# A change to a kernel

A Trainium2 kernel in raw Bass. Each change is traced through the code before it is run; then its result is given, and at the end why.

## The inputs

The reference program's inputs, by name, type and shape:

~~~text
L0_attn_x: float32 [8, 512, 128]
L0_attn_Wq: float32 [128, 128]
L0_attn_bq: float32 [128]
L0_attn_Wk: float32 [128, 128]
L0_attn_bk: float32 [128]
L0_attn_Wv: float32 [128, 128]
L0_attn_bv: float32 [128]
L0_attn_Wo: float32 [128, 128]
L0_attn_bo: float32 [128]
L0_attn_head_mask: float32 [16]
L0_ffn_Wfc_s: float32 [128, 512]
L0_ffn_bfc_s: float32 [512]
L0_ffn_Wproj_s: float32 [512, 128]
L0_ffn_bproj_s: float32 [128]
L0_ffn_Wr: float32 [128, 8]
L0_ffn_Wfc: float32 [8, 128, 512]
L0_ffn_bfc: float32 [8, 512]
L0_ffn_Wproj: float32 [8, 512, 128]
L0_ffn_bproj: float32 [8, 128]
~~~

## The kernel

This version passes the check below. Parts that the changes do not touch are left out, as marked.

~~~python
import struct
import concourse.bass as bass
from concourse import mybir
from contextlib import ExitStack
B, S, C = 8, 512, 128
H, D = 16, 8
J = 4
HG = H // J
P = 128
NT = S // P
PARTS = 3
PR = PARTS * D
# ... lines 13 to 16 left out
E, F = 8, 512
NE = E + 1
FC = F // P
EPS = 1e-5
TWO_MINUS_ONES = struct.unpack("f", struct.pack("I", 0xBF80BF80))[0]
NG = B * HG
K2 = 2
NC = NT * K2
TR = 128
TH = TR // P
TILES = K2 * B * S // TR + E - 1
REGION = B * S + TR
ROW = C + 1
DEEP = 4
EARLY = 4
RING = 8
TABLE = -(-TILES // RING) * RING
# ... lines 34 to 36 left out
def block_kernel(nc, x, WqT, WkT, WvT, WoT, bq, bk, bv, bo, head_mask, W1, b1, W2, b2, Wr, ident, iota8,
                 tri, region_at, row_ids, dump_ids, thresholds, tri8, tile_ids, tile_slots, region_row, out):
    f32, bf16, u32 = mybir.dt.float32, mybir.dt.bfloat16, mybir.dt.uint32
# ... lines 40 to 45 left out
    with ctx:
        def sb(name, shape, dt=f32):
            return ctx.enter_context(nc.sbuf_tensor(name, shape, dt))
        def sem(name):
            return ctx.enter_context(nc.semaphore(name))
        wq_sb, wk_sb, wv_sb = sb("wq_sb", [P, C]), sb("wk_sb", [P, C]), sb("wv_sb", [P, C])
        wo_sb = sb("wo_sb", [P, C])
        bq_sb, bk_sb = sb("bq_sb", [P, 1]), sb("bk_sb", [P, 1])
        bv_sb, bo_sb = sb("bv_sb", [P, C]), sb("bo_sb", [P, C])
        mask_sb = sb("mask_sb", [P, 1])
        w1_sb, b1_sb = sb("w1_sb", [P, NE, F]), sb("b1_sb", [P, NE, FC])
        w2_sb = sb("w2_sb", [P, NE, FC, C])
        b2_sb = sb("b2_sb", [P, NE, C])
        wr_sb = sb("wr_sb", [P, E])
        id_sb, id_bf = sb("id_sb", [P, P]), sb("id_bf", [P, P], bf16)
        iota_sb = sb("iota_sb", [P, E])
        neg_half, e_const = sb("neg_half", [P, B * NT]), sb("e_const", [P, B * NT])
        x_sb = sb("x_sb", [P, B * NT, C])
        stats = sb("stats", [P, B * NT, 6])
        mean, mean_d = sb("mean", [P, B * NT]), sb("mean_d", [P, B * NT])
        dev, mean_d2 = sb("dev", [P, B * NT]), sb("mean_d2", [P, B * NT])
        quarter, mean_d2q = sb("quarter", [P, NT]), sb("mean_d2q", [P, NT])
        neg_mean, neg_shift = sb("neg_mean", [P, NT]), sb("neg_shift", [P, NT])
        var_eps, rstd = sb("var_eps", [P, B * NT]), sb("rstd", [P, B * NT])
        xn = sb("xn", [P, 2, NT, C])
# ... lines 71 to 77 stand in the diff
        v_op = sb("v_op", [P, HG, NT, J, 32])
        mx = sb("mx", [P, 2, J * NT])
        mx_parts = sb("mx_parts", [P, P], bf16)
        mxT = sb("mxT", [SHIFTS * J * NT, 2, P], bf16)
        probs = sb("probs", [P, NT, J, S])
        o_t = sb("o_t", [P, S // 32, 32])
        o_rec = sb("o_rec", [P, S // 32, 2])
        o_all = sb("o_all", [P, S // 32, HG, D])
        o_sb = sb("o_sb", [P, S])
        logits, top8 = sb("logits", [P, NT, E]), sb("top8", [P, NT, 8])
# ... lines 88 to 90 left out
        l_diff, l_exp = sb("l_diff", [P, B * NT]), sb("l_exp", [P, B * NT])
        l_sum, top_p = sb("l_sum", [P, B * NT]), sb("top_p", [P, K2, B * NT])
        ids_sb = sb("ids_sb", [P, B * NT, K2], u32)
# ... lines 94 to 102 left out
        slot_u = sb("slot_u", [P, NC], u32)
# ... lines 104 to 113 left out
        parts = probs.rearrange("p i j s -> p (i j s)").bitcast(bf16)[:, 0:DEEP * 2 * PARTS * S]
        parts = parts.rearrange("p (u w k s) -> p u w k s", u=DEEP, w=2, k=PARTS)
        at = [0]
        def place(rows, *shape):
            n, lo = 1, at[0]
            for d in shape:
# ... lines 120 to 126 stand in the diff
        past_n = place(1, TABLE, E).rearrange("p (t e) -> p t e", t=TABLE)
        yT_tile = xn.rearrange("p a n c -> p (a n c)")[:, 0:2 * TR].rearrange("p (a t) -> p a t", a=2)
        r_tile = rest.rearrange("p a w s -> p (a w s)")[:, 0:TQ * TH * C].rearrange("p (a h c) -> p a h c", a=TQ, h=TH)
        w1_cur = qk32.rearrange("p a w f -> p (a w) f")
        w2_cur = [op.rearrange("p j s -> p (j s)").bitcast(f32)[:, F * n:F * (n + 1)].rearrange("p (c n) -> p c n", c=FC)
                  for op in k_op[0:TQ // 2] for n in range(2)]
        hid = probs[:, 0:2, :, :]
        hid_tile = probs[:, 0, :, :].rearrange("p c s -> p (c s)")[:, 0:2 * FC * TR].rearrange("p (a c t) -> p a c t", a=2, c=FC)
        r_at = [probs[:, 2:4, :, :].rearrange("p x y s -> p (x y s)")[:, NT * K2 * C * n:NT * K2 * C * (n + 1)] for n in range(B // 2)]
        r_at += [op.rearrange("p j s -> p (j s)").bitcast(f32) for op in q_op]
        r_seq = [at.rearrange("p (n k c) -> p n k c", n=NT, k=K2) for at in r_at]
        y_tile = probs[:, 2, :, :].rearrange("p y s -> p (y s)")[:, 0:RING * TH * ROW].rearrange("p (u h c) -> p u h c", u=RING, h=TH)
        ps = ctx.enter_context(nc.psum_tensor("ps", [P, 8, 512], f32))
        s_w1st, s_wom = sem("first_weights_loaded"), sem("wo_masked")
# ... lines 141 to 146 stand in the diff
        s_qk32, s_hi, s_rest = sem("qk32_ready"), sem("first_parts_ready"), sem("rest_ready")
        s_mid, s_lo, s_v, s_scr = sem("second_parts_ready"), sem("third_parts_ready"), sem("v_stored"), [sem(f"scratch_stored{u}") for u in range(DEEP)]
        s_ld = [sem(f"qk_op_loaded{g}") for g in range(HG)]
        s_sh = [sem(f"shift_rows_loaded{g}") for g in range(HG)]
        s_sa, s_max = sem("row_scores_in_psum"), sem("row_maxima_taken")
        s_ms, s_msp, s_mxTp, s_mxT = sem("max_split_steps"), sem("max_parts_ready"), sem("mxT_in_psum"), sem("mxT_ready")
        s_sb, s_exp = sem("key_scores_in_psum"), sem("probs_ready")
        s_vop, s_pv = sem("v_op_ready"), sem("pv_key_tiles_done")
        s_ot, s_orec, s_onrm, s_o = sem("o_transposed"), sem("o_reciprocal"), sem("o_normalised"), sem("o_ready")
        s_xbo, s_ap, s_x2 = sem("x_plus_bias"), sem("attention_projected"), sem("x2_ready")
        s_y, s_yTp, s_yT = sem("y_rows_ready"), sem("yT_in_psum"), sem("yT_ready")
        s_lgp, s_rt, s_gd, s_ge = sem("logits_in_psum"), sem("router_steps"), sem("logit_differences"), sem("logit_exps")
        s_fillrows, s_sl, s_yn, s_bn = sem("filling_rows_set"), sem("slot_sums"), sem("y_ready"), sem("ln2_begun")
        s_l2, s_scale, s_nb = sem("ln2_steps"), sem("ln2_scales_ready"), sem("ln2_normalising")
        s_lgc, s_ch, s_rkc = sem("logits_copied"), sem("experts_chosen"), sem("ranks_copied")
        s_sum, s_at = sem("count_folds"), sem("slot_folds")
        s_rk, s_slot, s_tab = sem("ranks_in_psum"), sem("slots_ready"), sem("table_steps")
        s_put, s_fill, s_route = sem("slots_written"), sem("filling_written"), sem("routing_constants")
        s_up, s_gelu, s_dn, s_mix = sem("shared_up_in_psum"), sem("shared_hidden_ready"), sem("shared_down_in_psum"), sem("shared_added")
        s_yl = [sem(f"y_tile_loaded{u}") for u in range(RING)]
        s_tT, s_tyT, s_tup, s_th = sem("tile_T_in_psum"), sem("tile_yT_ready"), sem("tile_up_in_psum"), sem("tile_hidden_ready")
        s_tdn, s_w1c, s_w2c, s_rid = sem("tile_down_in_psum"), sem("tile_w1_ready"), sem("tile_w2_ready"), sem("tile_row_ids")
        s_rt2, s_res = sem("tile_result_ready"), [sem(f"results_written{u}") for u in range(TQ)]
        s_rl, s_gate, s_b2s, s_fin = [sem(f"results_loaded{u}") for u in range(B)], sem("gate_steps"), sem("shared_bias_added"), sem("combined")
        s_partp, s_finp = sem("pool_combine_steps"), sem("combined_by_pool")
        s_part, s_cn, s_cntp = sem("first_choice_added"), sem("slot_steps"), sem("counts_in_psum")
        s_go, s_out = sem("scatter_steps"), sem("stored")
        def wait(eng, s, n):
            if not (isinstance(n, int) and n <= 0):
                eng.wait_ge(s, n)
# ... lines 177 to 187 left out
        N_WFFN = 2 * NE + 2
# ... lines 189 to 192 left out
        UP0, DN0 = 0, 4
        BK_TT, BK_TU, BK_TD = 0, 2, 6
        BK_S, BK_A, BK_O, BK_M = 0, 2, 6, 7
# ... lines 196 to 203 left out
        R, Q = 4, 2
        def e_tile(b, i):
            return b * NT + i
        def key_banks(b, hg):
            return J if isinstance(b, int) and b == B - 1 and hg >= HG - 2 else 2
        N_MAT = 4
        L2 = 9
        N_PAD = 5 + HG
# ... lines 212 to 217 stand in the diff
        @block.sync
        def _(sp):
            by_tile = x.rearrange("(n p) c -> p n c", p=P)
            first, others = TILE_PARTS
            sp.dma_start(x_sb[:, first, :], by_tile[:, first, :]).then_inc(s_x[0], 16)
            for dst, src in ((id_sb, ident), (wq_sb, WqT), (wk_sb, WkT)):
                sp.dma_start(dst[:, :], src).then_inc(s_w1st, 16)
            for dst, src in ((bq_sb, bq), (bk_sb, bk)):
                sp.dma_start(dst[:, :], src.rearrange("(c o) -> c o", o=1)).then_inc(s_w1st, 16)
            sp.dma_start(wv_sb[:, :], WvT).then_inc(s_w1st, 16)
            sp.dma_start(x_sb[:, others, :], by_tile[:, others, :]).then_inc(s_x[1], 16)
# ... lines 229 to 233 left out
            for j in range(J):
                src = WoT.rearrange("(g j d) n -> j g d n", g=HG, j=J)[j]
                sp.dma_start(wo_sb[32 * j:32 * j + 32, :], src).then_inc(s_wo, 16)
# ... lines 237 to 239 left out
            sp.dma_start(ids_sb[:, :, :], row_ids.rearrange("(n p) k -> p n k", p=P)).then_inc(s_route, 16)
# ... lines 241 to 345 left out
        def _(pool):
# ... lines 347 to 349 left out
            def ln1_rstd(n):
                some = slice(2 * NT * n, 2 * NT * (n + 1))
# ... lines 352 to 390 left out
            def ln2_scales(b):
                some, n = slice(0, NT), b * L2
                even, odd = stats[:, some, 0:3], stats[:, some, 3:6]
                pool.wait_ge(s_st, (B // 2) * 7 + b + 1)
                wait(pool, s_yn, b)
                nc.gpsimd.tensor_tensor(mean_d[:, some], even[:, :, 1], odd[:, :, 1], ALU.subtract).then_inc(s_l2, 1)
                nc.gpsimd.tensor_tensor(mean[:, some], even[:, :, 1], odd[:, :, 1], ALU.add).then_inc(s_l2, 1)
                nc.gpsimd.tensor_tensor(dev[:, some], even[:, :, 2], odd[:, :, 2], ALU.add).then_inc(s_l2, 1)
                pool.wait_ge(s_l2, n + 3)
                nc.gpsimd.tensor_tensor(mean_d2[:, some], mean_d[:, some], mean_d[:, some], ALU.mult).then_inc(s_l2, 1)
                nc.gpsimd.tensor_scalar(neg_mean[:, :], mean[:, some], -0.5, None, ALU.mult).then_inc(s_l2, 1)
                nc.gpsimd.tensor_scalar(dev[:, some], dev[:, some], 1.0 / C, EPS, ALU.mult, ALU.add).then_inc(s_l2, 1)
                pool.wait_ge(s_l2, n + 6)
                nc.gpsimd.tensor_tensor(mean_d2q[:, :], mean_d2[:, some], quarter[:, :], ALU.mult).then_inc(s_l2, 1)
                pool.wait_ge(s_l2, n + 7)
                nc.gpsimd.tensor_tensor(var_eps[:, some], mean_d2q[:, :], dev[:, some], ALU.add).then_inc(s_l2, 1)
                pool.wait_ge(s_l2, n + 8)
                nc.gpsimd.tensor_tensor(rstd[:, some], var_eps[:, some], neg_half[:, some], ALU.pow).then_inc(s_l2, 1)
                pool.wait_ge(s_l2, n + 9)
# ... lines 410 to 419 stand in the diff
                m = mx[:, g % 2, :]
                pool.wait_ge(s_max, (g + 1) * (J * NT // 2))
                wait(pool, s_mxTp, g)
                nc.gpsimd.tensor_copy(mx_parts[:, 0:J * NT], m).then_inc(s_ms, 1)
# ... lines 424 to 431 stand in the diff
                pool.wait_ge(s_apc, b + 1)
                sl = x_sb[:, b * NT:(b + 1) * NT, :]
                nc.gpsimd.tensor_tensor(sl, sl, projected[:, :].rearrange("p (n c) -> p n c", c=C), ALU.add).then_inc(s_x2, 1)
            def count_rows(b):
                pool.wait_ge(s_ch, b + 1)
                nc.gpsimd.tensor_tensor(sum4[:, :, :], chosen[:, 0:NC // 2, :], chosen[:, NC // 2:NC, :], ALU.add).then_inc(s_sum, 1)
                nc.gpsimd.tensor_tensor(l_diff[:, b * NT:(b + 1) * NT], top8[:, :, 1], top8[:, :, 0], ALU.subtract).then_inc(s_gd, 1)
                pool.wait_ge(s_sum, 2 * b + 1)
                nc.gpsimd.tensor_tensor(sum2[:, :, :], sum4[:, 0:2, :], sum4[:, 2:4, :], ALU.add).then_inc(s_sum, 1)
                pool.wait_ge(s_sum, 2 * b + 2)
                pool.wait_ge(s_cn, (b + 1) * Q)
                nc.gpsimd.tensor_tensor(seq_n[:, :], sum2[:, 0, :], sum2[:, 1, :], ALU.add).then_inc(s_cn, 1)
            def find_slots(b):
                pool.wait_ge(s_cn, (b + 1) * Q + 1)
                pool.wait_ge(s_rk, b + 1)
                nc.gpsimd.tensor_tensor(run_bf[:, :], run_bf[:, :], seq_n[:, :], ALU.add).then_inc(s_cn, 1)
                pool.wait_ge(s_rkc, b + 1)
                nc.gpsimd.tensor_tensor(at_f[:, :, :], at_f[:, :, :], chosen[:, :, :], ALU.mult).then_inc(s_at, 1)
                pool.wait_ge(s_at, 4 * b + 1)
                nc.gpsimd.tensor_tensor(at4[:, :, :], at_f[:, :, 0:E // 2], at_f[:, :, E // 2:E], ALU.add).then_inc(s_at, 1)
                pool.wait_ge(s_at, 4 * b + 2)
                nc.gpsimd.tensor_tensor(at2[:, :, :], at4[:, :, 0:2], at4[:, :, 2:4], ALU.add).then_inc(s_at, 1)
# ... lines 454 to 459 stand in the diff
                    pool.wait_ge(s_y, b + 1)
# ... lines 461 to 467 stand in the diff
            pool.wait_ge(s_wo, 16 * J)
            pool.wait_ge(s_w, 16 * N_W)
            nc.gpsimd.tensor_scalar(wo_sb[:, :], wo_sb[:, :], mask_sb[:, 0:1], None, ALU.mult).then_inc(s_wom, 1)
            pool.wait_ge(s_xn, B)
            with pool.Fori(0, B) as b:
                sl = x_sb[:, bass.ds(b * NT, NT), :]
                nc.gpsimd.tensor_tensor(sl, sl, bo_sb[:, :].unsqueeze(1).to_broadcast([P, NT, C]), ALU.add).then_inc(s_xbo, 1)
            pool.wait_ge(s_route, 16 * N_ROUTE)
            nc.gpsimd.tensor_copy(fill_sb[:, :, :, C:ROW].bitcast(u32), dump_sb[:, 0:E, :, :]).then_inc(s_fillrows, 1)
# ... lines 477 to 479 left out
            def gather_and_route(b):
                g, last = b * HG, b == B - 1
                max_split(g + 1)
                for n in range(NC):
                    if n == NC // 2:
# ... lines 485 to 487 left out
                    if n == NC - 1 and b > 0:
                        residual(b - 1)
                    if b > 1:
# ... lines 491 to 496 stand in the diff
                    y_row_ids(b - 1)
                if not last:
# ... lines 499 to 501 left out
                if b > 0:
                    count_rows(b - 1)
# ... lines 504 to 511 stand in the diff
            pool.wait_ge(s_gd, B)
            nc.gpsimd.tensor_tensor(l_exp[:, :], e_const[:, :], l_diff[:, :], ALU.pow).then_inc(s_ge, 1)
            def put_results(t, v):
                pool.wait_ge(s_rt2, t + 1)
                pool.sem_inc(s_go, 1)
# ... lines 517 to 525 left out
            pool.wait_ge(s_mix, EARLY)
            for n, b in enumerate(BY_POOL):
                some, r = slice(NT * b, NT * (b + 1)), r_seq[b]
                gates = top_p[:, :, some].rearrange("p k n -> p n k").unsqueeze(3).to_broadcast([P, NT, K2, C])
                pool.wait_ge(s_rl[b], 16)
                nc.gpsimd.tensor_tensor(r, r, gates, ALU.mult).then_inc(s_partp, 1)
                pool.wait_ge(s_partp, 2 * n + 1)
                nc.gpsimd.tensor_tensor(r[:, :, 0, :], r[:, :, 0, :], r[:, :, 1, :], ALU.add).then_inc(s_partp, 1)
                pool.wait_ge(s_partp, 2 * n + 2)
                nc.gpsimd.tensor_tensor(x_sb[:, some, :], x_sb[:, some, :], r[:, :, 0, :], ALU.add).then_inc(s_finp, 1)
        @block.scalar
        def _(act):
            act.wait_ge(s_w1st, 16 * N_W1ST)
            def copy_xnT(b, par):
                act.wait_ge(s_xnTp, b + 1)
                wait(act, s_vp, b - 1)
                nc.scalar.activation(xnT[:, par, :], ps[:, par, :], ACT.Copy).then_inc(s_xnT, 1)
            def first_parts(b, par, u, it):
                for w, (ready, bias) in enumerate(((s_qp, bq_sb), (s_kp, bk_sb))):
                    act.wait_ge(ready, b + 1)
                    wait(act, s_rest, 2 * (b - 2) + w + 1)
                    nc.scalar.activation(qk32[:, par, w, :], ps[:, 2 + 2 * w + par, :], ACT.Identity,
                                         bias=bias[:, 0:1]).then_inc(s_qk32, 1)
                    act.wait_ge(s_qk32, 2 * b + w + 1)
                    wait(act, s_scr[u], it * (16 * N_SCR))
                    nc.scalar.activation(parts[:, u, w, 0, :], qk32[:, par, w, :], ACT.Copy).then_inc(s_hi, 1)
            def second_parts(b, par, u):
                for w in range(2):
                    act.wait_ge(s_rest, 2 * b + w + 1)
                    nc.scalar.activation(parts[:, u, w, 1, :], rest[:, par, w, :], ACT.Copy).then_inc(s_mid, 1)
            def split(b, par, u, it):
                first_parts(b, par, u, it)
                if b + 1 in XNT_ACT:
                    copy_xnT(b + 1, 1 - par)
                if not (isinstance(b, int) and b == 0):
                    second_parts(b - 1, 1 - par, (u - 1) % DEEP)
            for u in range(DEEP):
                split(u, u % 2, u, 0)
            for u in range(DEEP):
                split(B - DEEP + u, u % 2, u, 1)
            second_parts(B - 1, 1, DEEP - 1)
# ... lines 567 to 578 stand in the diff
                act.wait_ge(s_vop, (b + 1) * HG)
                nc.scalar.activation(yT[:, b, :], ps[:, BK_M, :], ACT.Copy).then_inc(s_yT, 1)
            def copy_logits(b):
                act.wait_ge(s_lgp, b + 1)
                wait(act, s_rt, b * R)
                nc.scalar.activation(logits[:, :, :], ps[:, BK_M, 0:NT * E].rearrange("p (n e) -> p n e", e=E), ACT.Copy).then_inc(s_lgc, 1)
            def copy_ranks(b):
                act.wait_ge(s_rk, b + 1)
                wait(act, s_slot, b)
                nc.scalar.activation(at_f[:, :, :], ps[:, BK_M, 0:NC * E].rearrange("p (c e) -> p c e", e=E), ACT.Copy).then_inc(s_rkc, 1)
            def copy_projection(b):
                act.wait_ge(s_ap, b + 1)
                wait(act, s_x2, b)
                nc.scalar.activation(projected[:, :], ps[:, BK_M, :], ACT.Copy).then_inc(s_apc, 1)
            def max_out(b, hg):
# ... lines 594 to 599 left out
                nc.scalar.activation(mxT[:, hg % 2, :], ps[0:SHIFTS * J * NT, BK_M, 0:P], ACT.Copy).then_inc(s_mxT, 1)
            max_out(0, 0)
            def exps(b):
                first, last_b = isinstance(b, int) and b == 0, isinstance(b, int) and b == B - 1
                for hg in range(HG):
                    g = b * HG + hg
                    for i in range(NT):
                        wait(act, s_pv, (g - 1) * NT + i + 1)
                        for j in range(J):
# ... lines 609 to 621 left out
                                copy_yT(b - 1)
                            if step == LOGITS_STEP and not first:
                                copy_logits(b - 1)
# ... lines 625 to 647 stand in the diff
                for c in range(FC):
                    if c % 2 == 0:
                        act.wait_ge(s_tup, t * (FC // 2) + c // 2 + 1)
                    if c == 0:
                        wait(act, s_tdn, t - 1)
                    nc.scalar.activation(hid_tile[:, par, c, :], ps[:, BK_TU + 2 * par + c // 2, TR * (c % 2):TR * (c % 2 + 1)],
                                         ACT.Gelu_apprx_tanh, bias=b1_cur[:, v, c:c + 1]).then_inc(s_th, 1)
# ... lines 655 to 665 left out
        def _(dve):
            nc.vector.memset(mx_parts[:, :], 0.0).then_inc(s_idbf, 1)
            def moments(some, steps, at, part):
                even, odd = stats[:, some, 0:3], stats[:, some, 3:6]
                if part == 0:
                    dve.wait_ge(steps, at)
                    nc.vector.tensor_tensor(mean_d[:, some], even[:, :, 1], odd[:, :, 1], ALU.subtract).then_inc(steps, 1)
                    nc.vector.tensor_tensor(mean[:, some], even[:, :, 1], odd[:, :, 1], ALU.add).then_inc(steps, 1)
                    nc.vector.tensor_tensor(dev[:, some], even[:, :, 2], odd[:, :, 2], ALU.add).then_inc(steps, 1)
                elif part == 1:
                    dve.wait_ge(steps, at + 3)
                    nc.vector.tensor_tensor(mean_d2[:, some], mean_d[:, some], mean_d[:, some], ALU.mult).then_inc(steps, 1)
                    nc.vector.tensor_scalar(mean[:, some], mean[:, some], 0.5, None, ALU.mult).then_inc(steps, 1)
                    nc.vector.tensor_scalar(dev[:, some], dev[:, some], 1.0 / C, EPS, ALU.mult, ALU.add).then_inc(steps, 1)
                else:
                    dve.wait_ge(steps, at + 6)
                    nc.vector.scalar_tensor_tensor(out=var_eps[:, some], in0=mean_d2[:, some], scalar=0.25, in1=dev[:, some],
                                                   op0=ALU.mult, op1=ALU.add).then_inc(s_ve, 1)
            def ln1(n):
                some = slice(2 * NT * n, 2 * NT * (n + 1))
# ... lines 686 to 689 left out
                last.then_inc(s_st, 1)
# ... lines 691 to 738 left out
            def out_norm(b, pair, step):
# ... lines 740 to 748 left out
                elif step == 2:
# ... lines 750 to 752 left out
                    nc.vector.tensor_tensor(o_all[:, :, 2 * pair:2 * pair + 2, :], both[:, :, :, 1:1 + D],
                                            o_rec[:, :, :].unsqueeze(3).to_broadcast([P, S // 32, 2, D]),
                                            ALU.mult).then_inc(s_onrm, 1)
                elif pair == 1:
                    dve.wait_ge(s_onrm, n + 1)
                    wait(dve, s_ap, b)
                    nc.vector.transpose(o_sb[:, :], o_all[:, :, :, :].rearrange("p a g d -> p (a g d)")).then_inc(s_o, 1)
            def residual(b):
# ... lines 761 to 763 left out
                nc.vector.tensor_tensor(sl, ps[:, BK_M, :].rearrange("p (n c) -> p n c", c=C), sl, ALU.add).then_inc(s_x2, 1)
            def ln2_stats(b, half):
                if half == 0:
                    dve.wait_ge(s_x2, b + 1)
                    dve.sem_inc(s_bn, 1)
                for i in range(NT // 2 * half, NT // 2 * (half + 1)):
                    last = nc.vector.bn_stats(stats[:, i, :], x_sb[:, e_tile(b, i), :])
                if half == 1:
                    last.then_inc(s_st, 1)
            def copy_logits(b):
                dve.wait_ge(s_lgp, b + 1)
                nc.vector.tensor_copy(logits[:, :, :], ps[:, BK_M, 0:NT * E].rearrange("p (n e) -> p n e", e=E)).then_inc(s_lgc, 1)
            def router_step(b, step):
                half = slice(NT // 2 * (step % 2), NT // 2 * (step % 2 + 1))
                if step < 2:
                    if step == 0:
                        dve.wait_ge(s_lgc, b + 1)
                        wait(dve, s_gd, b)
                    dve.sem_inc(s_bn, 1)
# ... lines 783 to 790 left out
                else:
# ... lines 792 to 794 left out
                    nc.vector.tensor_tensor(chosen[:, :, :].rearrange("p (n k) e -> p n k e", k=K2),
                                            iota_sb[:, :].unsqueeze(1).unsqueeze(1).to_broadcast([P, NT, K2, E]),
                                            top_i[:, :, 0:K2].unsqueeze(3).to_broadcast([P, NT, K2, E]),
                                            ALU.is_equal).then_inc(s_ch, 1)
            def slot_step(b, step):
                if step == 0:
                    dve.wait_ge(s_rk, b + 1)
                    nc.vector.tensor_tensor(at_f[:, :, :], ps[:, BK_M, 0:NC * E].rearrange("p (c e) -> p c e", e=E),
# ... lines 803 to 808 stand in the diff
                if step == 0:
                    dve.wait_ge(s_ch, b + 1)
                    dve.wait_ge(s_cn, (b + 1) * Q)
                    nc.vector.reduce_sum(seq_n[:, :], chosen[:, :, :].rearrange("p c e -> p e c"), AX.X).then_inc(s_cn, 1)
                else:
                    dve.wait_ge(s_cn, (b + 1) * Q + 1)
                    dve.wait_ge(s_sl, 1)
                    nc.vector.tensor_tensor(run_bf[:, :], run_bf[:, :], seq_n[:, :], ALU.add).then_inc(s_cn, 1)
# ... lines 817 to 821 left out
            nc.vector.tensor_copy(tri_bf[:, :], tri_f[:, :]).then_inc(s_tab, 1)
            nc.vector.tensor_copy(reg_bf[:, :], reg_f[:, :]).then_inc(s_tab, 1)
            nc.vector.memset(ones_bf[:, :], 1.0).then_inc(s_tab, 1)
            nc.vector.memset(tab_e[:, :], 0).then_inc(s_tab, 1)
            nc.vector.memset(run_bf[:, :], 0.0).then_inc(s_cn, Q)
            dve.wait_ge(s_tab, N_MAT)
# ... lines 828 to 844 left out
                                router_step(b - 1, ROUTER_PAIRS.index(p))
            sequences(attend)
# ... lines 847 to 867 stand in the diff
            n_thr = B * S // TR
            dve.wait_ge(s_cntp, 1)
            step(1, nc.vector.tensor_copy(cnt[:, :], ps[0:1, BK_M, 0:E]))
            step(2, nc.vector.tensor_tensor(pad_row[:, :], cnt[:, :], regr_sb[:, :], ALU.add))
            step(3, nc.vector.tensor_tensor(over[:, :, :], cnt[:, :].unsqueeze(2).to_broadcast([1, E, n_thr]),
                                            thr_sb[:, :].unsqueeze(1).to_broadcast([1, E, n_thr]), ALU.is_gt))
# ... lines 874 to 876 left out
            step(7, nc.vector.tensor_tensor(past[:, :, :], tid_sb[:, :].unsqueeze(2).to_broadcast([1, TABLE, E]),
                                            tile_end[:, :].unsqueeze(1).to_broadcast([1, TABLE, E]), ALU.is_ge))
            nc.vector.reduce_sum(t_exp[:, :], past[:, :, :], AX.X).then_inc(s_tab, 1)
            step(9, nc.vector.tensor_tensor(past_n[:, :, :], past[:, :, :], n_tiles[:, :].unsqueeze(1).to_broadcast([1, TABLE, E]), ALU.mult))
            nc.vector.tensor_scalar(tab_e[:, 1:1 + TABLE], t_exp[:, :], float(E - 1), None, ALU.min).then_inc(s_tab, 1)
            step(11, nc.vector.reduce_sum(t_first[:, :], past_n[:, :, :], AX.X))
            step(12, nc.vector.scalar_tensor_tensor(out=t_row[:, :], in0=t_first[:, :], scalar=-float(TR), in1=tslot_sb[:, :],
# ... lines 884 to 894 stand in the diff
                dve.load(expert_regs[half], tab_e[0:1, bass.ds(it * RING + HALF * half, HALF + AHEAD)])
            def expert(u, tile):
                return dve.snap(expert_regs[u // HALF][u % HALF + tile + 1], min_val=0, max_val=E - 1)
            def copy_w1(v, e):
                nc.vector.tensor_copy(w1_cur[:, v, :], w1_sb[:, e, :])
                nc.vector.tensor_copy(b1_cur[:, v, :], b1_sb[:, e, :]).then_inc(s_w1c, 1)
            def copy_w2(v, e):
                nc.vector.tensor_copy(w2_cur[v], w2_sb[:, e, :, :]).then_inc(s_w2c, 1)
            def tile_yT(t, par):
                dve.wait_ge(s_tT, t + 1)
                wait(dve, s_tup, (t - 1) * (FC // 2))
                nc.vector.tensor_copy(yT_tile[:, par, :], ps[:, BK_TT + par, 0:TR]).then_inc(s_tyT, 1)
            def tile_result(t, v, before, u, e):
                wait(dve, s_res[v], before * (16 * TH))
                nc.vector.tensor_copy(row_id[:, v, :], y_tile[:, u, :, C].bitcast(u32)).then_inc(s_rid, 1)
                dve.wait_ge(s_tdn, t + 1)
                nc.vector.tensor_tensor(r_tile[:, v, :, :], ps[:, BK_TD + v % 2, 0:TH * C].rearrange("p (h c) -> p h c", c=C),
                                        b2_sb[:, bass.ds(e, 1), :].to_broadcast([P, TH, C]), ALU.add).then_inc(s_rt2, 1)
            def tile_step(it, u):
# ... lines 914 to 922 left out
                if left > 4:
                    dve.wait_ge(s_th, (t + 1) * FC)
# ... lines 925 to 929 left out
            load_half(0, 0)
            for v in range(TQ):
# ... lines 932 to 939 stand in the diff
                for u in range(RING):
                    tile_step(it, u)
            for t in range(TABLE - RING, TILES):
                tile_step(TABLE // RING - 1, t % RING)
# ... lines 944 to 946 left out
            nc.vector.tensor_scalar(l_sum[:, :], l_exp[:, :], 1.0, None, ALU.add).then_inc(s_gate, 1)
# ... lines 948 to 950 left out
            nc.vector.tensor_tensor(top_p[:, 1, :], l_exp[:, :], top_p[:, 0, :], ALU.mult).then_inc(s_gate, 1)
            dve.wait_ge(s_gate, 3)
            def combine(b, n):
                if b < EARLY or ORDER.index(("shared", b)) < ORDER.index(("routed", b)):
                    dve.wait_ge(s_mix, b + 1)
# ... lines 956 to 972 left out
        def _(pe):
# ... lines 974 to 980 left out
            def project(b, par):
                pe.wait_ge(s_xnT, b + 1)
                wait(pe, s_qk32, 2 * (b - 1))
                nc.tensor.matmul(ps[:, 2 + par, :], wq_sb[:, :], xnT[:, par, :], start=True, stop=True).then_inc(s_qp, 1)
                nc.tensor.matmul(ps[:, 4 + par, :], wk_sb[:, :], xnT[:, par, :], start=True, stop=True).then_inc(s_kp, 1)
# ... lines 986 to 1044 left out
            def max_rows(b, hg):
# ... lines 1046 to 1054 left out
                nc.tensor.matmul(ps[0:SHIFTS * J * NT, BK_M, 0:P], mx_parts[:, 0:SHIFTS * J * NT], id_bf[:, :],
                                 start=True, stop=True).then_inc(s_mxTp, 1)
            def project_out(b, i):
                if i == 0:
                    pe.wait_ge(s_wom, 1)
                    pe.wait_ge(s_o, b + 1)
                    last_b = isinstance(b, int) and b == B - 1
# ... lines 1062 to 1068 stand in the diff
                    last.then_inc(s_ap, 1)
            def transpose_y(b):
# ... lines 1071 to 1081 stand in the diff
                for i in range(NT):
                    last = nc.tensor.matmul(ps[:, BK_M, E * i:E * (i + 1)], yT[:, b, P * i:P * (i + 1)], wr_sb[:, :],
                                            start=True, stop=True)
# ... lines 1085 to 1109 left out
            pe.wait_ge(s_tab, N_MAT)
# ... lines 1111 to 1140 left out
                            if hg == 3 and s == RANKS_AT:
                                ranks(b - 1)
            sequences(attend)
# ... lines 1144 to 1186 stand in the diff
                pe.wait_ge(s_yl[u % RING], (it + u // RING + 1) * 16)
                wait(pe, s_tyT, t - 1)
                for h in range(TH):
                    last = nc.tensor.transpose(ps[:, BK_TT + par, P * h:P * (h + 1)], y_tile[:, u % RING, h, 0:C], id_sb[:, :])
                last.then_inc(s_tT, 1)
            def tile_up(t, v):
                par = v % 2
                pe.wait_ge(s_tyT, t + 1)
                pe.wait_ge(s_w1c, t + 1)
                for c in range(FC):
                    if c % 2 == 0:
                        wait(pe, s_th, (t - 2) * FC + c + 2)
# ... lines 1199 to 1202 left out
            def tile_down(t, v):
                par = v % 2
                pe.wait_ge(s_w2c, t + 1)
                pe.wait_ge(s_th, (t + 1) * FC)
                wait(pe, s_rt2, t - 1)
                for h in range(TH):
                    for c in range(FC):
                        last = nc.tensor.matmul(ps[:, BK_TD + par, C * h:C * (h + 1)], hid_tile[:, par, c, P * h:P * (h + 1)],
                                                w2_cur[v][:, c, :], start=(c == 0), stop=(c == FC - 1))
                last.then_inc(s_tdn, 1)
            def tile_step(it, u):
                t = it * RING + u
                left = TILES - t if isinstance(t, int) else TILES
                if left > 1:
                    tile_up(t + 1, (u + 1) % TQ)
# ... lines 1218 to 1226 stand in the diff
                for u in range(RING):
                    tile_step(it, u)
            for t in range(TABLE - RING, TILES):
                tile_step(TABLE // RING - 1, t % RING)
            pe.wait_ge(s_th, TILES * FC)
            pe.wait_ge(s_tyT, TILES)
            up(EARLY)
# ... lines 1234 to 1276 left out
~~~

## The check

Each version is built for the chip and then run in the instruction-level simulator with its race detector on. The run must end, and the outputs must be finite and agree with the reference within bounds. A version can fail by a data race, a semaphore race, a deadlock, NaN or inf, wrong values, a read of memory that it has not written, or a refusal by the build. The simulator fills memory that was never written with NaN and refuses most reads of bytes that still belong to an earlier tile. The race detector takes semaphore waits and drains, with what follows from them, as order. Queue order serves between TensorE's matmuls and transposes, except in the row-tile case below; on another engine it does not order a compute instruction's write after an earlier compute instruction's read, whatever the distance. It also counts as data races, when nothing orders them, two engines on one PSUM bank and 32-partition quadrant, reads included; two matmuls from different row tiles of one tiling mode into one bank and quadrant; and two Pool instructions in which different Q7 cores both read or both write the same 16 partitions, the cores being counted from each operand's start partition. A wait on an engine's compute instruction covers its earlier compute instructions. Most reads of SBUF or PSUM bytes last written under another tensor's name are refused, padding included.

## Change 1, to the kernel above

~~~diff
--- before.py
+++ after.py
@@ -71,7 +71,8 @@
         xnT = sb("xnT", [P, 2, S])
         qk32 = sb("qk32", [P, 2, 2, S])
         rest = sb("rest", [P, 2, 2, S])
-        route_sb = sb("route_sb", [P, NT * K2 * ROW + E * B * S // TR + E * E + K2 * TABLE * E])
+        warm = sb("warm", [P, 1])
+        route_sb = sb("route_sb", [P, 2 * NT * K2 * ROW + E * B * S // TR + E * E + K2 * TABLE * E])
         v_all = sb("v_all", [P, B, NT, C])
         q_op = [sb(f"q_op{g}", [P, J, S], bf16) for g in range(HG)]
         k_op = [sb(f"k_op{g}", [P, J, S], bf16) for g in range(HG)]
@@ -120,7 +121,7 @@
                 n *= d
             at[0] = lo + n
             return route_sb[0:rows, lo:lo + n]
-        y2 = place(P, NT, K2, ROW).rearrange("p (n k c) -> p n k c", n=NT, k=K2)
+        y2s = [place(P, NT, K2, ROW).rearrange("p (n k c) -> p n k c", n=NT, k=K2) for _ in range(2)]
         over = place(1, E, B * S // TR).rearrange("p (e n) -> p e n", e=E)
         upto = place(1, E, E).rearrange("p (e n) -> p e n", e=E)
         past = place(1, TABLE, E).rearrange("p (t e) -> p t e", t=TABLE)
@@ -141,6 +142,7 @@
         s_apc = sem("projection_copied")
         s_wo, s_x, s_w, s_wffn = sem("wo_loaded"), [sem("x_loaded0"), sem("x_loaded1")], sem("weights_loaded"), sem("ffn_weights_loaded")
         s_const, s_idbf, s_pad = sem("constants_set"), sem("id_bf_set"), sem("padding_set")
+        s_last, s_lrstd, s_ynv = sem("last_ln2_steps"), sem("last_rstd"), sem("y_ready_by_vector")
         s_st, s_ve, s_rstd = sem("ln_steps"), sem("ln_var_eps"), sem("ln_rstd")
         s_xn, s_xnTp, s_xnT = sem("xn_ready"), sem("xnT_in_psum"), sem("xnT_ready")
         s_qp, s_kp, s_vp = sem("q_in_psum"), sem("k_in_psum"), sem("v_in_psum")
@@ -212,6 +214,7 @@
         HALF_OUT = 16
         QUARTERS = [slice(32 * c, 32 * c + 32) for c in range(P // 32)]
         N_PADS, N_TAB = 2, N_MAT + 13
+        LAST_RSTD = 4
         BY_DVE = tuple(b for b in range(B) if b not in BY_POOL)
         ORDER = [("shared" if c == "s" else "routed", int(b)) for c, b in "r0 s4 r1 r4 s5 r5 r6 s6 r7 s7".split()]
         block = ctx.enter_context(nc.Block())
@@ -410,10 +413,10 @@
                 nc.gpsimd.tensor_tensor(neg_shift[:, :], neg_mean[:, :], rstd[:, some], ALU.mult).then_inc(s_scale, 1)
             def normalise_y(b):
                 pool.wait_ge(s_scale, b + 1)
-                wait(pool, s_put, b * (16 * NC))
-                wait(pool, s_yTp, b)
+                wait(pool, s_put, (b - 1) * (16 * NC))
+                wait(pool, s_yTp, b - 1)
                 for i in range(NT):
-                    last = nc.gpsimd.tensor_scalar(y2[:, i, :, 0:C], x_sb[:, e_tile(b, i), :].unsqueeze(1).to_broadcast([P, K2, C]),
+                    last = nc.gpsimd.tensor_scalar(y2s[b % 2][:, i, :, 0:C], x_sb[:, e_tile(b, i), :].unsqueeze(1).to_broadcast([P, K2, C]),
                                                    rstd[:, i:i + 1], neg_shift[:, i:i + 1], ALU.mult, ALU.add)
                 last.then_inc(s_yn, 1)
             def max_split(g):
@@ -424,8 +427,8 @@
                 pool.wait_ge(s_ms, g + 1)
                 nc.gpsimd.tensor_tensor(mx_parts[:, J * NT:2 * J * NT], m, mx_parts[:, 0:J * NT], ALU.subtract).then_inc(s_msp, 1)
             def y_row_ids(b):
-                wait(pool, s_put, b * (16 * NC))
-                nc.gpsimd.tensor_copy(y2[:, :, :, C].bitcast(u32), ids_sb[:, NT * b:NT * (b + 1), :]).then_inc(s_y, 1)
+                wait(pool, s_put, (b - 1) * (16 * NC))
+                nc.gpsimd.tensor_copy(y2s[b % 2][:, :, :, C].bitcast(u32), ids_sb[:, NT * b:NT * (b + 1), :]).then_inc(s_y, 1)
             def residual(b):
                 if b == 0:
                     pool.wait_ge(s_xbo, B)
@@ -454,6 +457,7 @@
                 pool.wait_ge(s_at, 4 * b + 3)
                 nc.gpsimd.tensor_tensor(slot_f[:, :], at2[:, :, 0], at2[:, :, 1], ALU.add).then_inc(s_at, 1)
                 pool.wait_ge(s_at, 4 * b + 4)
+                wait(pool, s_put, b * (16 * NC))
                 nc.gpsimd.tensor_copy(slot_u[:, :], slot_f[:, :]).then_inc(s_slot, 1)
             def put_rows(b, i, k):
                 if i == 0 and k == 0:
@@ -461,7 +465,11 @@
                     pool.wait_ge(s_slot, b + 1)
                     pool.sem_inc(s_go, 1)
                 nc.gpsimd.indirect_dma_start(slots, bass.IndirectOffsetOnAxis(slot_u[:, K2 * i + k:K2 * i + k + 1], 0),
-                                             y2[:, i, k, :], None).then_inc(s_put, 16)
+                                             y2s[b % 2][:, i, k, :], None).then_inc(s_put, 16)
+            def fold_bias():
+                pool.wait_ge(s_wffn, 16 * N_WFFN)
+                nc.gpsimd.tensor_tensor(b2_sb[:, 0:E, :], b2_sb[:, 0:E, :], b2_sb[:, E:E + 1, :].to_broadcast([P, E, C]),
+                                        ALU.add).then_inc(s_b2s, 1)
             gather_v(0, 0)
             gather_v(0, 1)
             max_split(0)
@@ -491,6 +499,8 @@
                         route_step(b, n)
                 gather_v(b, 3)
                 max_split(g + 3)
+                if b == 1:
+                    fold_bias()
                 if b > 0:
                     ln2_scales(b - 1)
                     normalise_y(b - 1)
@@ -504,8 +514,10 @@
                     find_slots(b - 1)
             sequences(gather_and_route)
             for n in range(NC):
+                if n == LAST_RSTD:
+                    pool.wait_ge(s_last, 7)
+                    nc.gpsimd.tensor_tensor(rstd[:, 0:NT], var_eps[:, 0:NT], neg_half[:, 0:NT], ALU.pow).then_inc(s_lrstd, 1)
                 put_rows(B - 2, n // K2, n % K2)
-            ln2_scales(B - 1)
             y_row_ids(B - 1)
             for n in range(NC):
                 put_rows(B - 1, n // K2, n % K2)
@@ -567,12 +579,11 @@
             def ln2_normalise(b, i):
                 if i == 0:
                     act.wait_ge(s_scale, b + 1)
-                    wait(act, s_put, b * (16 * NC))
-                    wait(act, s_yTp, b)
-                    act.sem_inc(s_nb, 1)
-                last = nc.scalar.activation(y2[:, i, :, 0:C], x_sb[:, e_tile(b, i), :].unsqueeze(1).to_broadcast([P, K2, C]),
+                    wait(act, s_put, (b - 1) * (16 * NC))
+                    wait(act, s_yTp, b - 1)
+                last = nc.scalar.activation(y2s[b % 2][:, i, :, 0:C], x_sb[:, e_tile(b, i), :].unsqueeze(1).to_broadcast([P, K2, C]),
                                             ACT.Identity, bias=neg_shift[:, i:i + 1], scale=rstd[:, i:i + 1])
-                if i == NT - 1:
+                if i == NT // 2 - 1:
                     last.then_inc(s_yn, 1)
             def copy_yT(b):
                 act.wait_ge(s_yTp, b + 1)
@@ -625,23 +636,29 @@
                             if step == RANKS_STEP and not first:
                                 copy_ranks(b - 1)
             sequences(exps)
+            nc.scalar.activation(warm[:, :], bq_sb[:, :], ACT.Gelu_apprx_tanh)
             act.wait_ge(s_wffn, 16 * N_WFFN)
             act.wait_ge(s_pv, NG * NT)
+            def gelu(b, c):
+                act.wait_ge(s_up, b * FC + c + 1)
+                if c == 0:
+                    wait(act, s_dn, b - 1)
+                nc.scalar.activation(hid[:, b % 2, c, :], ps[:, UP0 + c, :], ACT.Gelu_apprx_tanh,
+                                     bias=b1_sb[:, E, c:c + 1]).then_inc(s_gelu, 1)
             def gelus(b):
-                par = b % 2
                 for c in range(FC):
-                    act.wait_ge(s_up, b * FC + c + 1)
-                    if c == 0:
-                        wait(act, s_dn, b - 1)
-                    nc.scalar.activation(hid[:, par, c, :], ps[:, UP0 + c, :], ACT.Gelu_apprx_tanh,
-                                         bias=b1_sb[:, E, c:c + 1]).then_inc(s_gelu, 1)
+                    gelu(b, c)
             gelus(0)
-            for i in range(NT):
+            gelu(1, 0)
+            gelu(1, 1)
+            for i in range(NT // 2):
                 ln2_normalise(B - 1, i)
+            gelu(1, 2)
+            gelu(1, 3)
             copy_yT(B - 1)
-            for b in range(1, EARLY):
+            for b in range(2, EARLY):
                 gelus(b)
-            act.wait_ge(s_dn, EARLY)
+            act.wait_ge(s_dn, EARLY - 1)
             def tile_gelus(t, v):
                 par = v % 2
                 act.wait_ge(s_w1c, t + 1)
@@ -803,6 +820,7 @@
                                             chosen[:, :, :], ALU.mult).then_inc(s_sl, 1)
                 else:
                     dve.wait_ge(s_sl, 1)
+                    dve.wait_ge(s_put, b * (16 * NC))
                     with nc.allow_low_precision(reason="whole numbers, one of them not zero"):
                         nc.vector.reduce_sum(slot_u[:, :], at_f[:, :, :], AX.X).then_inc(s_slot, 1)
             def count_step(b, step):
@@ -847,21 +865,50 @@
             for step in range(4):
                 out_norm(B - 1, 1, step)
             residual(B - 1)
+            def last_scales():
+                some = slice(0, NT)
+                even, odd = stats[:, some, 0:3], stats[:, some, 3:6]
+                dve.wait_ge(s_st, (B // 2) * 7 + B)
+                dve.wait_ge(s_yn, B - 1)
+                nc.vector.tensor_tensor(mean_d[:, some], even[:, :, 1], odd[:, :, 1], ALU.subtract).then_inc(s_last, 1)
+                nc.vector.tensor_tensor(mean[:, some], even[:, :, 1], odd[:, :, 1], ALU.add).then_inc(s_last, 1)
+                nc.vector.tensor_tensor(dev[:, some], even[:, :, 2], odd[:, :, 2], ALU.add).then_inc(s_last, 1)
+                dve.wait_ge(s_last, 1)
+                nc.vector.tensor_tensor(mean_d2[:, some], mean_d[:, some], mean_d[:, some], ALU.mult).then_inc(s_last, 1)
+                dve.wait_ge(s_last, 3)
+                nc.vector.tensor_scalar(dev[:, some], dev[:, some], 1.0 / C, EPS, ALU.mult, ALU.add).then_inc(s_last, 1)
+                nc.vector.tensor_scalar(neg_mean[:, :], mean[:, some], -0.5, None, ALU.mult).then_inc(s_last, 1)
+                dve.wait_ge(s_last, 5)
+                nc.vector.scalar_tensor_tensor(out=var_eps[:, some], in0=mean_d2[:, some], scalar=0.25, in1=dev[:, some],
+                                               op0=ALU.mult, op1=ALU.add).then_inc(s_last, 1)
+                dve.wait_ge(s_lrstd, 1)
+                nc.vector.tensor_tensor(neg_shift[:, :], neg_mean[:, :], rstd[:, some], ALU.mult).then_inc(s_scale, 1)
+            def last_normalise(i):
+                if i == NT // 2:
+                    dve.wait_ge(s_scale, B)
+                    dve.wait_ge(s_put, (B - 2) * (16 * NC))
+                    dve.wait_ge(s_yTp, B - 2)
+                last = nc.vector.tensor_scalar(y2s[(B - 1) % 2][:, i, :, 0:C], x_sb[:, e_tile(B - 1, i), :].unsqueeze(1).to_broadcast([P, K2, C]),
+                                               rstd[:, i:i + 1], neg_shift[:, i:i + 1], ALU.mult, ALU.add)
+                if i == NT - 1:
+                    last.then_inc(s_ynv, 1)
             for half in range(2):
                 ln2_stats(B - 1, half)
+            last_scales()
+            for i in range(NT // 2, NT):
+                last_normalise(i)
             copy_logits(B - 1)
             for step in range(5):
                 router_step(B - 1, step)
-            nc.vector.tensor_tensor(l_diff[:, (B - 1) * NT:B * NT], top8[:, :, 1], top8[:, :, 0], ALU.subtract).then_inc(s_gd, 1)
             def add_shared(b):
                 dve.wait_ge(s_dn, b + 1)
                 sl = x_sb[:, NT * b:NT * (b + 1), :]
                 nc.vector.tensor_tensor(sl, ps[:, DN0 + b % 2, :].rearrange("p (n c) -> p n c", c=C), sl, ALU.add).then_inc(s_mix, 1)
-            add_shared(0)
             count_step(B - 1, 0)
             slot_step(B - 1, 0)
+            slot_step(B - 1, 1)
             count_step(B - 1, 1)
-            slot_step(B - 1, 1)
+            nc.vector.tensor_tensor(l_diff[:, (B - 1) * NT:B * NT], top8[:, :, 1], top8[:, :, 0], ALU.subtract).then_inc(s_gd, 1)
             def step(n, instruction):
                 instruction.then_inc(s_tab, 1)
                 dve.wait_ge(s_tab, N_MAT + n)
@@ -884,11 +931,7 @@
                                                     op0=ALU.mult, op1=ALU.add))
             step(13, nc.vector.scalar_tensor_tensor(out=tab_row[:, :], in0=t_exp[:, :], scalar=float(REGION), in1=t_row[:, :],
                                                     op0=ALU.mult, op1=ALU.add))
-            dve.wait_ge(s_mix, 1)
-            nc.vector.tensor_tensor(x_sb[:, :, :], x_sb[:, :, :], b2_sb[:, E:E + 1, :].to_broadcast([P, B * NT, C]), ALU.add).then_inc(s_b2s, 1)
-            dve.wait_ge(s_b2s, 1)
-            for b in range(1, EARLY):
-                add_shared(b)
+            add_shared(0)
             HALF = RING // 2
             expert_regs = [[dve.alloc_register(f"expert{half}_{n}") for n in range(HALF + AHEAD)] for half in range(2)]
             def load_half(it, half):
@@ -932,8 +975,12 @@
                 copy_w1(v, expert(0, v))
                 if v < 3:
                     copy_w2(v, expert(0, v))
-                if v < 2:
-                    tile_yT(v, v)
+            for b in range(1, EARLY - 1):
+                add_shared(b)
+            for v in range(2):
+                tile_yT(v, v)
+            add_shared(EARLY - 1)
+            dve.wait_ge(s_b2s, 1)
             for u in range(RING):
                 tile_step(0, u)
             with dve.Fori(1, TABLE // RING - 1) as it:
@@ -1062,7 +1109,9 @@
                     pe.wait_ge(s_mxT, NG if last_b else (b + 1) * HG + 2)
                     if last_b:
                         pe.wait_ge(s_rkc, B - 1)
-                for c in QUARTERS:
+                if isinstance(b, int) and b == B - 1:
+                    last = nc.tensor.matmul(ps[:, BK_M, C * i:C * (i + 1)], o_sb[:, P * i:P * (i + 1)], wo_sb[:, :], start=True, stop=True)
+                for c in () if isinstance(b, int) and b == B - 1 else QUARTERS:
                     last = nc.tensor.matmul(ps[c, BK_M, C * i:C * (i + 1)], o_sb[:, P * i + c.start:P * i + c.stop], wo_sb[:, :],
                                             start=True, stop=True)
                 if i == NT - 1:
@@ -1071,11 +1120,12 @@
                 pe.wait_ge(s_yn, b + 1)
                 last_b = isinstance(b, int) and b == B - 1
                 if last_b:
+                    pe.wait_ge(s_ynv, 1)
                     pe.wait_ge(s_x2, B)
                 else:
                     pe.wait_ge(s_mxT, (b + 2) * HG)
                 for i in range(NT):
-                    last = nc.tensor.transpose(ps[:, BK_M, P * i:P * (i + 1)], y2[:, i, 0, 0:C], id_sb[:, :])
+                    last = nc.tensor.transpose(ps[:, BK_M, P * i:P * (i + 1)], y2s[b % 2][:, i, 0, 0:C], id_sb[:, :])
                 last.then_inc(s_yTp, 1)
             def router(b):
                 pe.wait_ge(s_yT, b + 1)
@@ -1144,43 +1194,44 @@
             for k in range(2 * NT):
                 if PV_SLOTS[(HG - 1) % 2][k] >= J * NT:
                     pv(B - 1, HG - 1, k // 2, k % 2)
-            for i in range(NT):
-                project_out(B - 1, i)
             pe.wait_ge(s_wffn, 16 * N_WFFN)
             pe.wait_ge(s_exp, NG * J * NT)
             pe.wait_ge(s_max, NG * J * NT // 2)
-            def up(b):
-                for c in range(FC):
+            def up(b, chunks=range(FC)):
+                for c in chunks:
                     wait(pe, s_gelu, (b - 1) * FC + c + 1)
                     if c == 0:
                         pe.wait_ge(s_yT, b + 1)
                     nc.tensor.matmul(ps[:, UP0 + c, :], w1_sb[:, E, P * c:P * (c + 1)], yT[:, b, :],
                                      start=True, stop=True).then_inc(s_up, 1)
-            def down(b):
-                pe.wait_ge(s_gelu, (b + 1) * FC)
-                wait(pe, s_mix, b - 1)
-                for i in range(NT):
+            def down(b, tiles=range(NT)):
+                if 0 in tiles:
+                    pe.wait_ge(s_gelu, (b + 1) * FC)
+                    wait(pe, s_mix, b - 1)
+                for i in tiles:
                     for c in range(FC):
                         last = nc.tensor.matmul(ps[:, DN0 + b % 2, C * i:C * (i + 1)], hid[:, b % 2, c, P * i:P * (i + 1)],
                                                 w2_sb[:, E, c, :], start=(c == 0), stop=(c == FC - 1))
-                last.then_inc(s_dn, 1)
-            up(0)
+                if NT - 1 in tiles:
+                    last.then_inc(s_dn, 1)
+            up(0, range(FC - 1))
+            for i in range(NT):
+                project_out(B - 1, i)
+            up(0, (FC - 1,))
             up(1)
             transpose_y(B - 1)
-            down(0)
+            down(0, (0,))
             router(B - 1)
-            up(2)
+            down(0, (1, 2))
             ranks(B - 1)
+            down(0, (3,))
             pe.wait_ge(s_cn, (B + 1) * Q)
             nc.tensor.matmul(ps[:, BK_M, 0:E], ones_bf[:, :], run_bf[:, :], start=True, stop=True).then_inc(s_cntp, 1)
+            up(2)
             down(1)
-            for b in range(2, EARLY):
-                if b + 1 < EARLY:
-                    up(b + 1)
-                down(b)
-            pe.wait_ge(s_gelu, EARLY * FC)
-            pe.wait_ge(s_mix, EARLY)
-            pe.wait_ge(s_tab, N_MAT + 1)
+            for b in range(3, EARLY):
+                up(b)
+                down(b - 1)
             def tile_T(it, u):
                 t = it * RING + u
                 par = u % 2
@@ -1218,9 +1269,13 @@
                 if left > 2:
                     tile_T(it, u + 2)
                 tile_down(t, u % TQ)
+            pe.wait_ge(s_gelu, EARLY * FC)
             tile_T(0, 0)
             tile_T(0, 1)
+            down(EARLY - 1)
+            pe.wait_ge(s_tab, N_MAT + 1)
             tile_up(0, 0)
+            pe.wait_ge(s_mix, EARLY)
             for u in range(RING):
                 tile_step(0, u)
             with pe.Fori(1, TABLE // RING - 1) as it:
~~~

### Trace

1. Hunks in order.
- `warm` [P,1] added; `route_sb` gains NT*K2*ROW = 1032 words.
- `y2` becomes `y2s[0]`, `y2s[1]`, placed back to back.
- New semaphores `s_last`, `s_lrstd`, `s_ynv`; `LAST_RSTD = 4`.
- Pool: `normalise_y` and `y_row_ids` waits drop by one sequence; `find_slots` gains a `s_put` wait; `fold_bias` at b == 1; `ln2_scales(B-1)` goes, one `pow` enters the put loop.
- Act: `ln2_normalise` covers tiles 0, 1 and loses `sem_inc(s_nb)`; gelus interleaved; `s_dn` wait 4 becomes 3.
- DVE: `slot_step` waits on `s_put`; `last_scales`, `last_normalise`; count, slot and `add_shared` reordered; whole-`x_sb` bias add removed.
- PE: unsplit last projection, `s_ynv` wait, `up`/`down` in pieces, later `s_mix` and `s_tab` waits.

2. Space. Growth is 1032*4 = 4128 bytes plus one small tensor per partition. The big printed tensors come to about 195 KiB, but lines 88 to 113 hold undisclosed ones, so no total forms against roughly 208 KiB. This stays a small open risk. `place` advances `at[0]`, so the two y buffers and the tables are disjoint, and the size gained exactly one more buffer.

3. Is `y2s[b % 2]` legal if b is a register? `gather_and_route` is passed to the same `sequences` as the PE and Act callbacks, with no engine argument, and tests `if b > 1:` in Python. b is an int everywhere.

4. Reuse of a y buffer. `normalise_y(2)` writes `y2s[0]`, last read by the puts and transpose of sequence 0. It waits `s_put` >= 128 and `s_yTp` >= 1: exactly those. For b = 6, 640 and 5. For 0 the waits vanish and the buffer is fresh.

5. Can puts of a later sequence fill that DMA count early? The Trainium skill's DMA page warns that in-flight transfers sharing a semaphore can do so. `find_slots(b)` now waits `s_put` >= 128*b before writing `slot_u`, and `put_rows(b)` waits `s_slot` >= b+1. So puts of b start only when all 128*b increments have landed. For the last sequence DVE's `dve.wait_ge(s_put, b * (16 * NC))` = 896 does the same. This also protects `slot_u` against overwriting under a DMA's offsets. The 768 wait on Act and DVE follows Pool's `find_slots(6)` wait through `s_lrstd`, so it is already settled when reached.

6. `last_scales`. Before writing `mean_d`, `mean`, `dev`, `neg_mean`, `neg_shift`, DVE waits `s_yn` >= 7, whose increment comes after Pool's last readers. `s_last`: three sums give 3; `mean_d2` 4 (needs only the first); `dev` 5, `neg_mean` 6; wait 5 covers both inputs of `var_eps`, 7. Pool's `pow` waits 7, and that chain also passes `s_yn` 7, so its overwrite of `rstd` is ordered after its own reads. The mathematics matches: 0.25*d² plus dev, shift = -0.5*sum*rstd. `s_scale` gets seven from Pool and an eighth from DVE, ordered by `s_yn` and `s_lrstd`.

7. Is there a cycle? Pool issues puts 0 to 3 of sequence 6, needing `s_slot` 7 from itself, then waits `s_last` 7, which needs only `s_yn` 7 and the stats. DVE then waits `s_lrstd`. No cycle.

8. Last y tiles. Act writes tiles 0, 1 and raises `s_yn` to 8; DVE writes 2, 3 and raises `s_ynv`. Both wait `s_put` 768 and `s_yTp` 6, sequence 5's users of `y2s[1]`. PE waits both before transposing. Does `put_rows(7)` see both? It waits `s_slot` 8, which follows ranks, router, yT and the transpose; it also waits `s_y` 8 for ids.

9. `s_nb` is no longer incremented. No printed line waits on it, but lines 241 to 345 are left out; nothing can be rested on them.

10. `fold_bias`. Each expert bias gains the shared bias once. The two gates are p0 and p0*l_exp with p0 from 1 + l_exp, so they sum to 1 and the result gains the shared bias exactly once. When those weights are issued is left out, so a stall in Pool at b = 1 cannot be ruled out from print.

11. The removed DVE block held the full `x_sb` add and its waits. `combine` still waits `s_mix` for the early ones, and Pool's combine waits `s_mix` 4, so `x_sb` stays ordered.

12. PE start. `up(0, range(3))` writes banks 0 to 2 after `s_exp` and `s_max` are complete. Act gelu 3 needs `s_up` 4, issued after the projection, which needs only `s_o`, `s_mxT`, `s_rkc`. `up(1)` waits gelus 1 to 4; Act runs gelus 5 and 6 before normalising, and `s_up` 6 precedes `transpose_y`. `down(0)` needs gelu 4. No cycle. Pieces of `down(0)` in bank 4 are complete accumulation groups, and router writes between them are in bank 7, so they clear nothing there.

13. Last projection: one 128-column matmul per i replaces four 32-column quarters of the same `o_sb` columns; same values, K = 128, same rows.

14. Bank 7: `count_step(7, 1)` waits `s_sl` 1, after DVE's read of ranks; PE waits `s_cn` >= 18 = 2 + 8*2. DVE's `slot_step(7, 1)` now precedes it and waits only on Pool's puts. Closed.

15. Shared outputs. `down(2)` waits `s_mix` 1, so bank 4 was read; `add_shared(0)` needs `s_dn` 1 and the table steps, which need `s_cntp`, issued earlier. `down(3)` waits `s_mix` 2; DVE does `add_shared(1)`, then (2) at `s_dn` 3, then `tile_yT(0)`, (1). PE issues both tile transposes before `down(3)`, then DVE meets `s_dn` 4. Forward progress holds.

16. Banks for tiles: `tile_T` uses 0, 1 after `s_gelu` 16; `tile_up(0)` uses 2, 3; `tile_up(1)` uses 4, 5, after `s_mix` 4. `tile_down(1)` in bank 7 follows `s_tab` N_MAT+1.

17. Does tile gelu overwrite `hid`? `hid_tile` occupies 1024 words of `probs[:, 0]`, the buffer of even b. Act's `s_dn` >= 3 covers `down(2)`; `down(3)` reads `probs[:, 1]`. `w1_cur` and `w2_cur` are now written after `s_dn` 1, which already follows every attention matmul.

18. `warm` reads loaded `bq_sb` and is never read. `l_diff` is moved, with `top8` unchanged, and still gives `s_gd` its eighth count.

19. No printed line yields a fault. The riskiest new access is reuse of `y2s` and `slot_u` under in-flight puts, closed by the added `s_put` waits. Residual doubt lies in left-out space, the `s_nb` waiters and weight issue time. The version is expected to pass.

Verdict before the run: it passes the check (chance of passing: 77 in 100).

### Result

The version passed the check.

## Why change 1 passed

A near version failed with a data race:

~~~text
RaceCondition: Single-core race (core 0)
WRITE(slot_u) without proper synchronization with prior op READ(slot_u) that updates slots_written to 16, but this WRITE only waited on slots_written >= 0.
Prior Instruction I-1010 :  PL DMACopy out=[dt.float32@slots_set:[[129, 34816], [1, 129]]] in=[dt.float32@route_sb_set:[[3536, 128], [1, 129]], dt.uint32@slot_u_set:[[8, 128], [1, 1]], R[Pool_last_index_1008]] queue=qPoolDynamic mode=Copy oob_is_err=True cce_op=AluOpType.bypass single_packet=False ant_dge_precooked=False  update:S[slots_written]+=16
[cut]
~~~

From that version to this one:

~~~diff
--- before.py
+++ after.py
@@ -143,5 +143,5 @@
         s_wo, s_x, s_w, s_wffn = sem("wo_loaded"), [sem("x_loaded0"), sem("x_loaded1")], sem("weights_loaded"), sem("ffn_weights_loaded")
         s_const, s_idbf, s_pad = sem("constants_set"), sem("id_bf_set"), sem("padding_set")
-        s_last, s_ynv = sem("last_ln2_steps"), sem("y_ready_by_vector")
+        s_last, s_lrstd, s_ynv = sem("last_ln2_steps"), sem("last_rstd"), sem("y_ready_by_vector")
         s_st, s_ve, s_rstd = sem("ln_steps"), sem("ln_var_eps"), sem("ln_rstd")
         s_xn, s_xnTp, s_xnT = sem("xn_ready"), sem("xnT_in_psum"), sem("xnT_ready")
@@ -215,4 +215,5 @@
         QUARTERS = [slice(32 * c, 32 * c + 32) for c in range(P // 32)]
         N_PADS, N_TAB = 2, N_MAT + 13
+        LAST_RSTD = 4
         BY_DVE = tuple(b for b in range(B) if b not in BY_POOL)
         ORDER = [("shared" if c == "s" else "routed", int(b)) for c, b in "r0 s4 r1 r4 s5 r5 r6 s6 r7 s7".split()]
@@ -457,4 +458,5 @@
                 nc.gpsimd.tensor_tensor(slot_f[:, :], at2[:, :, 0], at2[:, :, 1], ALU.add).then_inc(s_at, 1)
                 pool.wait_ge(s_at, 4 * b + 4)
+                wait(pool, s_put, b * (16 * NC))
                 nc.gpsimd.tensor_copy(slot_u[:, :], slot_f[:, :]).then_inc(s_slot, 1)
             def put_rows(b, i, k):
@@ -513,4 +515,7 @@
             sequences(gather_and_route)
             for n in range(NC):
+                if n == LAST_RSTD:
+                    pool.wait_ge(s_last, 7)
+                    nc.gpsimd.tensor_tensor(rstd[:, 0:NT], var_eps[:, 0:NT], neg_half[:, 0:NT], ALU.pow).then_inc(s_lrstd, 1)
                 put_rows(B - 2, n // K2, n % K2)
             y_row_ids(B - 1)
@@ -877,7 +882,5 @@
                 nc.vector.scalar_tensor_tensor(out=var_eps[:, some], in0=mean_d2[:, some], scalar=0.25, in1=dev[:, some],
                                                op0=ALU.mult, op1=ALU.add).then_inc(s_last, 1)
-                dve.wait_ge(s_last, 7)
-                nc.vector.tensor_tensor(rstd[:, some], var_eps[:, some], neg_half[:, some], ALU.mult).then_inc(s_last, 1)
-                dve.wait_ge(s_last, 8)
+                dve.wait_ge(s_lrstd, 1)
                 nc.vector.tensor_tensor(neg_shift[:, :], neg_mean[:, :], rstd[:, some], ALU.mult).then_inc(s_scale, 1)
             def last_normalise(i):
~~~

The easiest place to break was `slot_u`, which stays single while the y rows got two buffers. In `gather_and_route(b)` Pool runs `normalise_y(b - 1)` and `y_row_ids(b - 1)` before `find_slots(b - 1)`. In the kernel before the change both waited `s_put` >= b * (16 * NC), 128 per sequence, which also covered the later write of `slot_u`. With `y2s` they wait for (b - 1) * 128, so for sequence 1 the wait vanishes.

The near version lacked `wait(pool, s_put, b * (16 * NC))` before `nc.gpsimd.tensor_copy(slot_u[:, :], slot_f[:, :])`. Its message says the write of `slot_u` "only waited on slots_written >= 0" although the put I-1010 reads `slot_u_set` and raises the count to 16. The write is not named; it is likely `find_slots(1)`. The added wait asks for 128 there, 768 in `find_slots(6)`, and DVE's own `dve.wait_ge(s_put, b * (16 * NC))` asks for 896 in the last sequence.

The rule is in the check and the message: a compute instruction's write must be ordered, by a wait or a drain or what follows from them, after the completion of an earlier DMA read of the same bytes. The DMA skill page adds that only the full count means completion. The other differing lines move `rstd` to a Pool `pow`; the near version used `ALU.mult` there, a value fault that its message does not show.

On a chip. No chip run of this version is shown, and a pass in the simulator leaves that open.

The trace in hindsight. The forecast was right. Step 5 decided it: it found that the added `s_put` wait keeps `slot_u` from being overwritten under a put, and gave 128 * b and 896 correctly. It did not say that the doubled y buffers had removed the old cover.

Step 14 is false where it says `slot_step(7, 1)` "waits only on Pool's puts": the code also has `dve.wait_ge(s_sl, 1)` before it. The conclusion stands. Step 12 has the same kind of slip: it says that the projection "needs only `s_o`, `s_mxT`, `s_rkc`", but `project_out` also has `pe.wait_ge(s_wom, 1)`. Pool raises that semaphore before its sequences, so this adds no cycle.

Step 3 leaned on the unprinted body of `sequences`, step 10 on unprinted gate lines and weight issue, steps 2 and 9 on unprinted allocations and waiters. The pass settles the doubts on space, on `s_nb` and on a stall in `fold_bias`, for the simulator and build.

To carry over. When a buffer is doubled and its reuse wait is relaxed by one round, list every other single buffer that the old wait also covered, such as the offsets that an in-flight indirect DMA reads, and check that each has its own full-count wait.
